# A change to a kernel

A Trainium2 kernel in Tile. Each change is traced through the code before it is run; then its result is given, and at the end why.

## The kernel

This version passes the check below. Parts that the changes do not touch are left out, as marked.

~~~python
# ... lines 1 to 5 stand in the diff
from concourse._compat import with_exitstack
from concourse.masks import make_identity
F32 = mybir.dt.float32
U32 = mybir.dt.uint32
AF = mybir.ActivationFunctionType
ALU = mybir.AluOpType
AX = mybir.AxisListType
PSUM = bass.MemoryType.PSUM
P = 128
D = 256
# ... lines 16 to 21 stand in the diff
LOWEST = -3.0e38
PH, PK, PT = 8, 64, 10
PS = 13
HS = PH * PS
NHI, NLO = 128, 32
# ... lines 27 to 35 stand in the diff
    nc = tc.nc
    B = a["x"].shape[0]
    NT = 2 * B
    CAP = B * S
    serial = [0]
    def T(pool, shape, tag, dt=F32, bufs=None):
        serial[0] += 1
        return pool.tile(shape, dt, tag=tag, name=f"{tag}_{serial[0]}", bufs=bufs)
    def pool(stack, name, bufs=1, space=None):
        kw = {} if space is None else {"space": space}
        return stack.enter_context(tc.tile_pool(name=name, bufs=bufs, **kw))
    cst = pool(ctx, "cst")
    xt = []
    for b in range(B):
        t = T(cst, [P, 2, D], f"x{b}")
        nc.sync.dma_start(t, a["x"][b].rearrange("(t p) d -> p t d", p=P))
        xt.append(t)
    ident = T(cst, [P, P], "ident")
    make_identity(nc, ident)
    colv = T(cst, [P, N_COLV], "colv")
# ... lines 56 to 63 stand in the diff
    nc.vector.memset(eps, EPS)
    mv = T(cst, [P, NT, 2], "mv")
    rstd = T(cst, [P, NT], "rstd")
    def col(c, n=1):
        return colv[:, c : c + n]
    def row(c, n):
        return rowv[:, c : c + n]
    def layernorm_stats(wk):
        for i in range(NT):
            st = T(wk, [P, 6], "bnst")
            nc.vector.bn_stats(st, xt[i // 2][:, i % 2, :])
            nc.vector.bn_aggr(mv[:, i, :], st)
        std = T(wk, [P, NT], "std")
        nc.scalar.activation(std, mv[:, :, 1], AF.Sqrt, bias=eps)
        nc.vector.reciprocal(rstd, std)
    def normalized(wk, b):
        xn = T(wk, [P, 2, D], "xn")
        for t in range(2):
            i = 2 * b + t
            nc.vector.tensor_scalar(
# ... lines 84 to 89 stand in the diff
            for t in range(2):
                nc.tensor.transpose(pt[:, dc, t, :], xn[:, t, dc * P : (dc + 1) * P], ident)
        nc.scalar.copy(dst, pt.rearrange("p c t n -> p c (t n)"))
    def project(o, w, c0, n, rhs, stop=True):
        for dc in range(2):
            nc.tensor.matmul(o, lhsT=w[:, dc, c0 : c0 + n], rhs=rhs[:, dc, :], start=dc == 0, stop=stop and dc == 1)
    def project_rows(o, xT, tok, w, c0, n, bias=None):
        nr = o.shape[0]
        if bias is not None:
            nc.tensor.matmul(o, lhsT=ones[:, 0:nr], rhs=bias, start=True, stop=False)
        for dc in range(2):
# ... lines 101 to 285 stand in the diff
        ps = pool(st, "ps3", 2, PSUM)
        ps2 = pool(st, "big3", 2, PSUM)
        NC = 16
        L = 4
        STEPS = NLO // L
        NA, NB = 2 * PT, (PT - 2) * 3
        def route(u, res):
            b, t = divmod(u, 2)
            xn = T(wk, [P, D], "xn")
            nc.scalar.activation(
                xn, xt[b][:, t, :], AF.Identity, bias=shift[:, u : u + 1], scale=rstd[:, u : u + 1]
            )
            pt = T(ps, [P, 2, P], "t1")
            for dc in range(2):
                nc.tensor.transpose(pt[:, dc, :], xn[:, dc * P : (dc + 1) * P], ident)
            xnT = T(wk, [P, 2, P], "xnT", bufs=5)
            nc.scalar.copy(xnT, pt)
            pq = T(ps2, [P, 4, P], "big")
            for c in range(4):
                project(pq[:, c, :], wq, c * P, P, xnT)
            qT = T(wk, [P, 4, P], "qT")
            for c in range(4):
                nc.scalar.activation(qT[:, c, :], pq[:, c, :], AF.Identity, bias=col(C_PBQ + c))
            sc = T(wk, [P, 2 * PH, PK], "sc", bufs=2)
            for c in range(0, 4, 2):
                pS = T(ps2, [P, 2, 2 * P], "big")
                for k in range(2):
                    nc.tensor.matmul(pS[:, k, :], lhsT=qT[:, c + k, :], rhs=keys12, start=True, stop=True)
                nc.scalar.copy(sc[:, 4 * c : 4 * c + 8, :].rearrange("p (c n) k -> p c (n k)", c=2), pS)
            yield
            v = T(wk, [P, 2 * PH, 16], "v")
            vi = T(wk, [P, 2 * PH, 16], "vi", U32)
            for g in range(2 * PH):
                scratch = T(wk, [P, PK], "scratch", bufs=2)
                nc.vector.max(out=v[:, g, 0:8], in_=sc[:, g, :])
                nc.vector.max_index(out=vi[:, g, 0:8], in_max=v[:, g, 0:8], in_values=sc[:, g, :])
                nc.vector.match_replace(
                    out=scratch, in_to_replace=v[:, g, 0:8], in_values=sc[:, g, :], imm_value=LOWEST
# ... lines 324 to 346 left out
            bv = T(wk, [P, PH, 16], "bv")
# ... lines 348 to 366 left out
            X = T(wk, [P, 3, PH, NA + NB], "X")
# ... lines 368 to 396 left out
        def turned(slots):
            pt = T(ps, [HS, 3, P], "t1")
            for i in range(3):
                nc.tensor.transpose(pt[:, i, :], slots[:, i].rearrange("p h s -> p (h s)"), ident)
            wij = T(wk, [HS, 3, P], "wij", bufs=2)
            nc.scalar.copy(wij, pt)
            return wij
# ... lines 404 to 434 left out
        def dense(acc, xnT, gate, s, held):
            if s < STEPS:
# ... lines 437 to 439 left out
                hg = T(wk, [NHI, L, P], "hg", bufs=4)
                nc.scalar.activation(hg, ph, AF.Gelu)
                nc.gpsimd.tensor_tensor(hg, hg, gate[:, s * L : (s + 1) * L, :], ALU.mult)
                held.append(hg)
            if s >= LAG:
                hg = held.pop(0)
                for i in range(L):
                    l = (s - LAG) * L + i
                    nc.tensor.matmul(acc, lhsT=hg[:, i, :], rhs=w_up[:, l, :], start=l == 0, stop=l == NLO - 1)
        nc.sync.dma_start(out[CAP : CAP + P, :], a["zeros"][0:P, 0:D])
        for r in range(0, NE * CAP, 8 * P):
            nc.sync.dma_start(rows[r : r + 8 * P, :], a["zeros"])
        layernorm_stats(wk)
        shift = T(w3, [P, NT], "shift")
        nc.vector.scalar_tensor_tensor(shift, mv[:, :, 0], -1.0, rstd, ALU.mult, ALU.mult)
        routed = spreading = summing = None
        with tc.manual_schedule(engines={mybir.EngineType.PE}):
            for v in range(NT + 3):
                res = {}
                routing = route(v, res) if v < NT else iter(())
                if spreading is not None:
                    gate = T(wk, [NHI, NLO, P], "gate", bufs=2)
                if summing is not None:
                    acc = T(ps2, [P, D], "acc")
                    held = []
                next(routing, None)
                for s in range(STEPS):
                    if summing is not None:
                        dense(acc, summing[0], summing[1], s, held)
                    if spreading is not None:
                        spread(gate, spreading[1], s)
                    next(routing, None)
                    if s == 2 and routed is not None:
                        wij = turned(routed["slots"])
                for _ in routing:
                    pass
                if summing is not None:
                    for s in range(STEPS, STEPS + LAG):
                        dense(acc, summing[0], summing[1], s, held)
                    b, t = divmod(v - 3, 2)
                    nc.vector.tensor_add(xt[b][:, t, :], xt[b][:, t, :], acc)
# ... lines 481 to 536 stand in the diff
        nc.vector.tensor_reduce(bsum, row(R_SC, 3), AX.X, ALU.add)
        for b in range(B):
            cx = T(wk, [NQ, D], "cx")
            nc.sync.dma_start(cx, a["ctx"][b])
            cT = T(wk, [P, 2, NQ], "cT")
            nc.sync.dma_start(cT, a["ctxT"][b].rearrange("(c p) q -> p c q", p=P))
            qc = T(wk, [P, 2, NQ], "qc")
            for dc in range(2):
                nc.vector.tensor_scalar(
                    qc[:, dc, :], cT[:, dc, :], col(C_WCQ + dc), col(C_WC + dc), ALU.mult, ALU.add
                )
            pr = T(ps, [1, NQ], "row")
            for dc in range(2):
                nc.tensor.matmul(pr, lhsT=col(C_WQ + dc), rhs=cT[:, dc, :], start=dc == 0, stop=dc == 1)
            qrow = T(wk, [1, NQ], "qrow")
            nc.vector.tensor_scalar(qrow, pr, bsum, None, ALU.add)
            xn = normalized(wk, b)
            xcat = T(wk, [P, 8, S], "xcat")
            transposed(ps, xn, xcat[:, 0:2, :])
            nm = T(wk, [P, 2], "nm")
            aT = T(wk, [NQ, 2, P], "aT")
            for t in range(2):
                p_s = T(ps, [P, NQ], "t2")
                project_rows(p_s, xcat, slice(t * P, (t + 1) * P), qc, 0, NQ, qrow)
                nc.vector.tensor_reduce(nm[:, t : t + 1], p_s, AX.X, ALU.max, negate=True)
                e = T(wk, [P, NQ], "e")
                z = T(wk, [P, 1], "z")
                nc.scalar.activation(e, p_s, AF.Exp, bias=nm[:, t : t + 1], accum_out=z)
                nc.vector.reciprocal(z, z)
                nc.vector.tensor_scalar(e, e, z, None, ALU.mult)
                pt = T(ps, [NQ, P], "t1")
                nc.tensor.transpose(pt, e, ident)
                nc.scalar.copy(aT[:, t, :], pt)
            pc = T(ps, [P, 2, S], "t2")
            for dc in range(2):
                nc.tensor.matmul(
                    pc[:, dc, :],
                    lhsT=cx[:, dc * P : (dc + 1) * P],
# ... lines 575 to 590 left out
            pb = T(ps, [P, 2], "row")
# ... lines 592 to 619 left out
    TS = 2 * P
    NTL = 2 * CAP // TS + NE - 1
    with ExitStack() as st:
        w6 = pool(st, "w6")
        ws = pool(st, "ws", 2)
        wk = pool(st, "wk6", 2)
        s6 = st.enter_context(ExitStack())
        ps = pool(s6, "ps6", 2, PSUM)
# ... lines 628 to 631 left out
        def iota(shape, tag, step, base=0, by_row=0):
            t = T(w6, [P, shape], tag)
            nc.gpsimd.iota(
                t, pattern=[[step, shape]], base=base, channel_multiplier=by_row, allow_small_or_imprecise_dtypes=True
# ... lines 636 to 687 left out
        pr = T(ps, [P, 2, NT, NE], "rank", bufs=1)
# ... lines 689 to 780 left out
        for i in range(NT):
            pt = T(ps, [NE, P], "t1")
# ... lines 783 to 792 left out
        ps = pool(st, "ps7", 2, PSUM)
        for j in range(NTL):
# ... lines 795 to 797 left out
            w1 = wt[:, 0 : 2 * FF].rearrange("p (c f) -> p c f", c=2)
# ... lines 799 to 801 left out
            pt = T(ps, [P, 2, 2, P], "t1")
            for h in range(2):
# ... lines 804 to 823 left out
                to = T(wk, [P, 1], f"to{h}", bufs=3)
                nc.vector.scalar_tensor_tensor(
                    to, xg[:, R_TOKEN : R_TOKEN + 1], spare, real[:, j, h : h + 1], ALU.subtract, ALU.mult
                )
                toi = T(wk, [P, 1], f"toi{h}", U32, bufs=3)
                nc.vector.tensor_add(toi, to, spare)
                ids.append(toi)
                share.append(sh)
            xT = T(wk, [P, 2, TS], "xT")
            nc.scalar.copy(xT, pt.rearrange("p c t n -> p c (t n)"))
            hT = T(wk, [P, FF // P, TS], "hT")
            for fc in range(FF // P):
                ph = T(ps, [P, TS], "h")
                project(ph, w1, fc * P, P, xT)
                nc.scalar.activation(hT[:, fc, :], ph, AF.Relu, bias=b1[:, fc : fc + 1])
            for h in range(2):
                y = T(ps, [P, D], "y")
                for fc in range(FF // P):
                    nc.tensor.matmul(
                        y,
                        lhsT=hT[:, fc, h * P : (h + 1) * P],
                        rhs=w2[:, fc, :],
                        start=fc == 0,
                        stop=fc == FF // P - 1,
                    )
                ys = T(wk, [P, D], f"ys{h}", bufs=3)
                nc.vector.tensor_scalar(ys, y, share[h][:, 0:1], None, ALU.mult)
                nc.gpsimd.indirect_dma_start(
                    out=out[:, :],
                    out_offset=bass.IndirectOffsetOnAxis(ap=ids[h], axis=0),
                    in_=ys,
                    in_offset=None,
                    compute_op=ALU.add,
                )
def arrays_of(np, v):
    f = np.float32
    def cols(u):
        return np.asarray(u).reshape(-1, P).T
    def rows(*us):
        return np.concatenate([np.asarray(u).reshape(1, -1) for u in us], axis=1)
# ... lines 864 to 870 stand in the diff
            r = hh * 64 + half * 32
# ... lines 872 to 882 stand in the diff
        "ctx": ctx,
# ... lines 884 to 894 stand in the diff
        "rowv": rows(
# ... lines 896 to 918 stand in the diff
                np.asarray(v["L1_ffn_W1"]).reshape(NE, 2, P, FF).transpose(0, 2, 1, 3).reshape(NE, P, -1),
                np.asarray(v["L1_ffn_b1"]).reshape(NE, FF // P, P).transpose(0, 2, 1),
                np.asarray(v["L1_ffn_W2"]).reshape(NE, FF // P, P, D).transpose(0, 2, 1, 3).reshape(NE, P, -1),
            ],
            axis=2,
        ),
        "m_wr": np.asarray(v["L1_ffn_Wr"]),
        "zeros": np.zeros((8 * P, RW), f),
        "m_b2": np.asarray(v["L1_ffn_b2"]),
    }
    return {n: np.ascontiguousarray(u) for n, u in arrays.items()}
def kernel(**inputs):
    import numpy as np
    import concourse.bacc as bacc
    from concourse.bass_utils import run_bass_kernel_spmd
    arrays = arrays_of(np, inputs)
    nc = bacc.Bacc("TRN2", target_bir_lowering=False, num_devices=1)
    aps = {
        n: nc.dram_tensor(f"in_{n}", u.shape, mybir.dt.from_np(u.dtype), kind="ExternalInput").ap()
        for n, u in arrays.items()
    }
    shape = arrays["x"].shape
    n = shape[0] * shape[1]
    out = nc.dram_tensor("out_y", (n + P, D), F32, kind="ExternalOutput").ap()
    with tile.TileContext(nc) as tc:
        tile_decoder(tc, aps, out)
    r = run_bass_kernel_spmd(nc, [{f"in_{n}": u for n, u in arrays.items()}], core_ids=[0])
    return r.results[0]["out_y"][:n].reshape(shape)
~~~

## The check

Each version is built for the chip and then run in the instruction-level simulator with its race detector on. The run must end, and the outputs must be finite and agree with the reference within bounds. A version can fail by a data race, a semaphore race, a deadlock, NaN or inf, wrong values, a read of memory that it has not written, or a refusal by the build. The simulator fills memory that was never written with NaN and refuses most reads of bytes that still belong to an earlier tile. Tile gives a tile its slot at its first write; tiles of one tag take their slots in the order in which the code first writes them, while other ready work may be reordered; a deadlock over slots is found when the kernel is built.

## Change 1, to the kernel above

~~~diff
--- before.py
+++ after.py
@@ -1,5 +1,6 @@
 import math
 from contextlib import ExitStack
+from itertools import zip_longest
 import concourse.bass as bass
 import concourse.tile as tile
 from concourse import mybir
@@ -16,6 +17,7 @@
 S = 256
 NH = 16
 DH = 16
+HG, HR = 4, 32
 NQ = 120
 EPS = 1e-5
 NEG = -1.0e30
@@ -27,9 +29,9 @@
 NE, FF = 8, 1024
 R_W, R_FIRST, R_TOKEN, RW = 256, 258, 259, 260
 WX = 2 * FF + FF // P + FF // P * D
-C_XBQ, C_XBK, C_PBQ, C_ABQ, C_OCR, C_ABK, C_WCQ, C_WC, C_WQ = 0, 2, 4, 8, 10, 12, 14, 16, 18
+C_XBQ, C_XBK, C_PBQ, C_ABQ, C_OCR, C_ABK, C_XBV, C_ABV, C_WCQ, C_WC, C_WQ = 0, 4, 8, 12, 16, 20, 24, 26, 28, 30, 32
 N_COLV = C_WQ + 2
-R_XBV, R_XBO, R_ABV, R_ABO, R_BL, R_BR, R_SC = 0, 256, 512, 768, 1024, 1280, 1288
+R_XBO, R_ABO, R_BL, R_BR, R_SC = 0, 256, 512, 768, 776
 N_ROWV = R_SC + 3
 @with_exitstack
 def tile_decoder(ctx: ExitStack, tc: tile.TileContext, a: dict, out: bass.AP, last: int = 6):
@@ -56,8 +58,6 @@
     nc.scalar.dma_start(colv, a["colv"])
     rowv = T(cst, [1, N_ROWV], "rowv")
     nc.scalar.dma_start(rowv, a["rowv"])
-    hmask = T(cst, [P, 8], "hmask")
-    nc.scalar.dma_start(hmask, a["hmask"])
     ones = T(cst, [1, P], "ones")
     nc.vector.memset(ones, 1.0)
     eps = T(cst, [P, 1], "eps")
@@ -84,6 +84,17 @@
                 xn[:, t, :], xt[b][:, t, :], mv[:, i, 0:1], rstd[:, i : i + 1], ALU.subtract, ALU.mult
             )
         return xn
+    def fresh(wk, b, group=4):
+        if b % group == 0:
+            ts = range(2 * b, 2 * (b + group))
+            for i in ts:
+                st = T(wk, [P, 6], "bnst")
+                nc.vector.bn_stats(st, xt[i // 2][:, i % 2, :])
+                nc.vector.bn_aggr(mv[:, i, :], st)
+            std = T(wk, [P, 2 * group], "std")
+            nc.scalar.activation(std, mv[:, ts.start : ts.stop, 1], AF.Sqrt, bias=eps)
+            nc.vector.reciprocal(rstd[:, ts.start : ts.stop], std)
+        return normalized(wk, b)
     def transposed(ps, xn, dst):
         pt = T(ps, [P, 2, 2, P], "t1")
         for dc in range(2):
@@ -101,185 +112,319 @@
             nc.tensor.matmul(
                 o, lhsT=xT[:, dc, tok], rhs=w[:, dc, c0 : c0 + n], start=bias is None and dc == 0, stop=dc == 1
             )
-    def by_head(kbd, kT):
-        n = kT.shape[2]
-        for g in range(2):
-            nc.gpsimd.tensor_tensor(
-                kbd[:, g, :, 0:n],
-                kT[:, g, :].unsqueeze(1).to_broadcast([P, 8, n]),
-                hmask.unsqueeze(2).to_broadcast([P, 8, n]),
-                ALU.mult,
-            )
-    def attend(wk, ps, ps2, qT, kbd, vp, keys, masks, w, c_out, bias, b):
-        for qt in range(2):
-            nk = keys(qt)
-            kts = [(k0, min(P, nk - k0)) for k0 in range(0, nk, P)]
-            hs = 8 // len(kts)
-            ncol = P * len(kts)
-            o = T(ps, [P, NH, DH + 1], "t2")
-            for h0 in range(0, NH, hs):
-                sc = T(ps2, [P, hs, ncol], "sc")
-                hb = hs // 2
-                for i in range(2):
-                    g, hg = divmod(h0 + i * hb, 8)
-                    m = masks(qt)
-                    nc.tensor.matmul(
-                        sc[:, i * hb : (i + 1) * hb, 0:nk],
-                        lhsT=qT[:, g, qt * P : (qt + 1) * P],
-                        rhs=kbd[:, g, hg : hg + hb, 0:nk],
-                        start=True,
-                        stop=m is None,
+    def run(stages, n):
+        with tc.manual_schedule(engines={mybir.EngineType.PE}):
+            for v in range(n + len(stages) - 1):
+                going = [stage(v - i) for i, stage in enumerate(stages) if 0 <= v - i < n]
+                held = {}
+                while going:
+                    for g in list(going):
+                        if g in held:
+                            continue
+                        try:
+                            step = next(g)
+                        except StopIteration:
+                            going.remove(g)
+                            continue
+                        if step is not None:
+                            held[g] = step
+                    if held and (len(held) == 2 or len(going) == len(held)):
+                        for pair in zip_longest(*(mms for mms, _ in held.values())):
+                            for mm in pair:
+                                if mm is not None:
+                                    mm()
+                        for _, after in held.values():
+                            after()
+                        held = {}
+    class Attention:
+        def __init__(self, pools, prepare, kts, causal=None, band=None, qbias=None, w=None, brow=None):
+            self.wk, self.ps, self.psa, self.psb = pools
+            self.prepare_, self.kts, self.causal, self.band = prepare, kts, causal, band
+            self.qbias, self.w, self.brow = qbias, w, brow
+            self.c = {}
+        def stages(self):
+            return [self.prepare, self.maxima, self.weigh, self.finish]
+        def prepare(self, b):
+            self.c[b] = {}
+            yield from self.prepare_(b, self.c[b])
+        def turned(self, dst, src, bias=None):
+            for gp in range(0, HG, 2):
+                pt = T(self.ps, [P, 2, 2, P], "t1")
+                for g in range(2):
+                    for t in range(2):
+                        h = HG * (gp + g)
+                        nc.tensor.transpose(
+                            pt[:, g, t, :], src[:, t, h : h + HG, :].rearrange("p h r -> p (h r)"), ident
+                        )
+                pf = pt.rearrange("p g t n -> p g (t n)")
+                if bias is None:
+                    nc.scalar.copy(dst[:, gp : gp + 2, :], pf)
+                else:
+                    for g in range(2):
+                        nc.scalar.activation(
+                            dst[:, gp + g, :], pf[:, g, :], AF.Identity, bias=bias[:, gp + g : gp + g + 1]
+                        )
+                yield
+        def scores(self, sc, lhs, ls, rhs, rs, g0, ng, rp):
+            def one(r, g):
+                rows_ = slice(HR * (rp + r), HR * (rp + r + 1))
+                nc.tensor.matmul(
+                    sc[0 : ls.stop - ls.start, r, g, 0 : rs.stop - rs.start],
+                    lhsT=lhs[rows_, g0 + g, ls],
+                    rhs=rhs[rows_, g0 + g, rs],
+                    start=True,
+                    stop=True,
+                )
+            return [lambda r=r, g=g: one(r, g) for g in range(ng) for r in range(2)]
+        def maxima(self, b):
+            c, wk = self.c[b], self.wk
+            if "kT" not in c:
+                c["kT"] = T(wk, [P, HG, S], "kT", bufs=3)
+                yield from self.turned(c["kT"], c["k"])
+            qT = T(wk, [P, HG, S], "qT")
+            yield from self.turned(qT, c["q"], self.qbias)
+            for qt in range(2):
+                qs = slice(qt * P, (qt + 1) * P)
+                nk = sum(kn for k0, kn, q0 in self.kts if q0 < (qt + 1) * P)
+                ng = 4 if nk <= P else 2
+                for g0 in range(0, HG, ng):
+                    for rp in (0, 2):
+                        sc = T(self.psa, [P, 2, ng, 512 // ng], "sa")
+                        mms = self.scores(sc, qT, qs, c["kT"], slice(0, nk), g0, ng, rp)
+                        to = c["q"][:, qt, HG * g0 : HG * (g0 + ng), DH].rearrange("p (g r) -> p r g", r=HG)
+                        to = to[:, rp : rp + 2, :]
+                        def after(sc=sc, to=to, nk=nk, ng=ng):
+                            if self.causal is None:
+                                nc.vector.tensor_reduce(to, sc[:, :, :, 0:nk], AX.X, ALU.max)
+                                return
+                            own = T(wk, [P, 2, ng, P], "own", bufs=1)
+                            for r in range(2):
+                                nc.vector.tensor_tensor(
+                                    own[:, r],
+                                    sc[:, r, :, nk - P : nk],
+                                    self.causal.unsqueeze(1).to_broadcast([P, ng, P]),
+                                    ALU.add,
+                                )
+                            if nk == P:
+                                nc.vector.tensor_reduce(to, own, AX.X, ALU.max)
+                                return
+                            m = T(wk, [P, 2, 2, ng], "m2")
+                            nc.vector.tensor_reduce(m[:, 0], sc[:, :, :, 0 : nk - P], AX.X, ALU.max)
+                            nc.vector.tensor_reduce(m[:, 1], own, AX.X, ALU.max)
+                            nc.vector.tensor_tensor(to, m[:, 0], m[:, 1], ALU.max)
+                        yield mms, after
+        def weigh(self, b):
+            c, wk = self.c[b], self.wk
+            qmT = T(wk, [P, HG, S], "qmT")
+            yield from self.turned(qmT, c["q"], self.qbias)
+            c["pT"] = {}
+            per = max(512 // (S - q0) for k0, kn, q0 in self.kts)
+            for gp in range(0, HG, per):
+                for kt in reversed(range(len(self.kts))):
+                    k0, kn, q0 = self.kts[kt]
+                    nq = S - q0
+                    ng = 512 // nq
+                    for g0 in range(gp, gp + per, ng):
+                        for rp in (2, 0):
+                            sc = T(self.psb, [P, 2, ng, nq], "sb")
+                            mms = self.scores(sc, c["kT"], slice(k0, k0 + kn), qmT, slice(q0, S), g0, ng, rp)
+                            pT = T(wk, [P, 2, ng, nq], "pT", bufs=self.pbufs)
+                            for g in range(ng):
+                                c["pT"][kt, g0 + g, rp] = pT, g
+                            def after(sc=sc, pT=pT, kt=kt, kn=kn, ng=ng):
+                                nc.scalar.activation(pT[0:kn], sc[0:kn], AF.Exp, scale=1.0 / math.sqrt(DH))
+                                if self.causal is not None:
+                                    own = pT[:, :, :, 0:P]
+                                    nc.gpsimd.affine_select(
+                                        own, own, pattern=[[0, 2], [0, ng], [1, P]], compare_op=ALU.is_ge, fill=0.0,
+                                        base=0, channel_multiplier=-1,
+                                    )
+                                if self.band is not None:
+                                    q1, n = self.band[kt]
+                                    for r in range(2):
+                                        own = pT[:, r, :, q1 : q1 + n]
+                                        nc.gpsimd.tensor_tensor(
+                                            own, own, self.bandf[:, kt, 0:n].unsqueeze(1).to_broadcast([P, ng, n]),
+                                            ALU.mult,
+                                        )
+                            yield mms, after
+        def finish(self, b):
+            c, wk, ps = self.c[b], self.wk, self.ps
+            oS = T(wk, [P, HG, S], "oS", bufs=1)
+            for g0 in range(0, HG, 2):
+                oT = T(ps, [P, 2, S], "t2")
+                for g in range(2):
+                    for qt in range(2):
+                        kts = [kt for kt in range(len(self.kts)) if self.kts[kt][2] <= qt * P]
+                        for kt in kts:
+                            k0, kn, q0 = self.kts[kt]
+                            for r in range(HG):
+                                pT, i = c["pT"][kt, g0 + g, r // 2 * 2]
+                                nc.tensor.matmul(
+                                    oT[HR * r : HR * (r + 1), g, qt * P : (qt + 1) * P],
+                                    lhsT=c["v"][0:kn, kt, HG * (g0 + g) + r, :],
+                                    rhs=pT[0:kn, r % 2, i, qt * P - q0 : (qt + 1) * P - q0],
+                                    start=kt == kts[0],
+                                    stop=kt == kts[-1],
+                                )
+                    yield
+                nc.scalar.copy(oS[:, g0 : g0 + 2, :], oT)
+                yield
+            for t in range(2):
+                ts = slice(t * P, (t + 1) * P)
+                o = T(ps, [P, NH, HR], "t2")
+                for g in range(HG):
+                    nc.tensor.transpose(
+                        o[:, HG * g : HG * (g + 1), :].rearrange("p h r -> p (h r)"), oS[:, g, ts], ident
                     )
-                    if m is not None:
-                        k0, add = m
-                        n = add.shape[1]
-                        nc.tensor.matmul(
-                            sc[:, i * hb : (i + 1) * hb, k0 : k0 + n],
-                            lhsT=ident,
-                            rhs=add.unsqueeze(1).to_broadcast([P, hb, n]),
-                            start=False,
-                            stop=True,
-                        )
-                mx = T(wk, [P, hs], "mx")
-                nc.vector.tensor_reduce(mx, sc[:, :, 0:nk], AX.X, ALU.max)
-                pr = T(wk, [P, hs, ncol], "pr")
-                nc.vector.tensor_tensor(
-                    pr[:, :, 0:nk], sc[:, :, 0:nk], mx.unsqueeze(2).to_broadcast([P, hs, nk]), ALU.subtract
-                )
-                nc.scalar.activation(pr[:, :, 0:nk], pr[:, :, 0:nk], AF.Exp, scale=1.0 / math.sqrt(DH))
-                blocks = [(h, j, k0, kn) for h in range(hs) for j, (k0, kn) in enumerate(kts)]
-                for q0 in range(0, len(blocks), 4):
-                    pt = T(ps, [P, 4, P], "t1")
-                    kp = kts[0][1]
-                    for i, (h, j, k0, kn) in enumerate(blocks[q0 : q0 + 4]):
-                        nc.tensor.transpose(pt[0:kn, i, :], pr[:, h, k0 : k0 + kn], ident)
-                    pT = T(wk, [P, 4, P], "pT")
-                    (nc.scalar.copy if q0 else nc.vector.tensor_copy)(pT[0:kp], pt[0:kp])
-                    for i, (h, j, k0, kn) in enumerate(blocks[q0 : q0 + 4]):
-                        nc.tensor.matmul(
-                            o[:, h0 + h, :],
-                            lhsT=pT[0:kn, i, :],
-                            rhs=vp[0:kn, j, h0 + h, :],
-                            start=j == 0,
-                            stop=j == len(kts) - 1,
-                        )
-            rs = T(wk, [P, NH], "rs")
-            nc.vector.reciprocal(rs, o[:, :, DH])
-            ao = T(wk, [P, NH, DH], "ao")
-            nc.vector.tensor_tensor(ao, o[:, :, 0:DH], rs.unsqueeze(2).to_broadcast([P, NH, DH]), ALU.mult)
-            aof = ao.rearrange("p h d -> p (h d)")
-            pt = T(ps, [P, 2, P], "t1")
-            for c in range(2):
-                nc.tensor.transpose(pt[:, c, :], aof[:, c * P : (c + 1) * P], ident)
-            aoT = T(wk, [P, 2, P], "aoT")
-            nc.scalar.copy(aoT, pt)
-            y = T(ps, [P, D], "t2")
-            project_rows(y, aoT, slice(0, P), w, c_out, D, bias)
-            nc.vector.tensor_add(xt[b][:, qt, :], xt[b][:, qt, :], y)
-    def value_tiles(wk, kts):
-        vps = []
-        for i in range(2):
-            vp = T(wk, [P, kts, NH, DH + 1], f"vp{i}")
-            nc.vector.memset(vp, 1.0)
-            vps.append(vp)
-        return vps
+                rs = T(wk, [P, NH], "rs")
+                nc.vector.reciprocal(rs, o[:, :, DH])
+                ao = T(wk, [P, NH, DH], "ao")
+                nc.vector.tensor_tensor(ao, o[:, :, 0:DH], rs.unsqueeze(2).to_broadcast([P, NH, DH]), ALU.mult)
+                c["ao", t] = ao
+                yield
+            for t in range(2):
+                aof = c["ao", t].rearrange("p h d -> p (h d)")
+                pt = T(ps, [P, 2, P], "t2")
+                for k in range(2):
+                    nc.tensor.transpose(pt[:, k, :], aof[:, k * P : (k + 1) * P], ident)
+                aoT = T(wk, [P, 2, P], "aoT")
+                nc.scalar.copy(aoT, pt)
+                c["aoT", t] = aoT
+                yield
+            for t in range(2):
+                y = T(ps, [P, D], "t2")
+                project_rows(y, c["aoT", t], slice(0, P), self.w, 0, D, self.brow)
+                nc.vector.tensor_add(xt[b][:, t, :], xt[b][:, t, :], y)
+                yield
+            del self.c[b]
+    def ringed(pool_, shape, tag, n, value):
+        ring = []
+        for i in range(n):
+            t = T(pool_, shape, f"{tag}{i}")
+            nc.gpsimd.memset(t, value)
+            ring.append(t)
+        return ring
+    def folded(st_pool, ps, w, bv, bo):
+        pb = T(ps, [1, D], "t1")
+        for c in range(2):
+            nc.tensor.matmul(pb, lhsT=col(bv + c), rhs=w[:, c, :], start=c == 0, stop=c == 1)
+        r = T(st_pool, [1, D], "brow")
+        nc.vector.tensor_add(r, pb, row(bo, D))
+        return r
     def done():
         for b in range(B):
             nc.sync.dma_start(out[b * S : (b + 1) * S, :].rearrange("(t p) d -> p t d", p=P), xt[b])
     rows = T(pool(ctx, "dr", 1, bass.MemoryType.DRAM), [NE * CAP, RW], "rows")
-    s3w = ctx.enter_context(ExitStack())
-    pw = pool(s3w, "pw")
-    w_dn = T(pw, [P, 2, NLO, NHI], "w_dn")
-    w_up = T(pw, [P, NLO, D], "w_up")
     with ExitStack() as st:
         w1 = pool(st, "w1")
-        wa = T(w1, [P, 2, 5 * D], "wa")
+        wa = T(w1, [P, 2, 3 * D], "wa")
         nc.sync.dma_start(wa, a["l0a_w"].rearrange("(c p) e -> p c e", p=P))
         wo = T(w1, [P, 2, D], "wo")
         nc.sync.dma_start(wo, a["l0a_wo"].rearrange("(c p) e -> p c e", p=P))
-        rope = T(w1, [P, 2, S], "rope")
+        rope = T(w1, [P, 2, 3, DH // 2], "rope")
         nc.scalar.dma_start(rope, a["rope"])
         causal = T(w1, [P, P], "causal")
         nc.scalar.dma_start(causal, a["causal"])
-        wx = T(w1, [P, 2, 4 * D], "wx")
+        wx = T(w1, [P, 2, 5 * D], "wx")
         nc.sync.dma_start(wx, a["l0x_w"].rearrange("(c p) e -> p c e", p=P))
-        vps = value_tiles(w1, 2)
-        for dc in range(2):
-            nc.sync.dma_start(w_dn[:, dc], a["p_dn"][dc * P : (dc + 1) * P])
-        nc.sync.dma_start(w_up, a["p_up"])
+        ks = ringed(w1, [P, 2, NH, HR], "k", 2, 0.0)
+        for t in ks:
+            nc.vector.memset(t[:, :, :, DH : DH + 1], -1.0)
+        qs = ringed(w1, [P, 2, NH, HR], "q", 3, 0.0)
+        vs = ringed(w1, [P, 2, NH, HR], "v", 4, 1.0)
         wk = pool(st, "wk1", 2)
         ps = pool(st, "ps1", 2, PSUM)
-        ps2 = pool(st, "sc1", 2, PSUM)
-        layernorm_stats(wk)
-        for b in range(B):
+        ps2 = pool(st, "sc1", 1, PSUM)
+        pools = (wk, ps, ps2, ps2)
+        half = DH // 2
+        def self_prepare(b, c):
             xnT = T(wk, [P, 2, S], "xnT")
-            transposed(ps, normalized(wk, b), xnT)
-            heads = []
-            for which in range(2):
-                hT = T(wk, [P, 2, S], "kT" if which == 0 else "qT")
-                for g in range(2):
-                    pp = T(ps, [P, 2, S], "t2")
-                    for sw in range(2):
-                        project(pp[:, sw, :], wa, (2 * which + sw) * D + g * P, P, xnT)
-                    rt = T(wk, [P, 2, S], "rt")
-                    nc.vector.tensor_tensor(rt, pp, rope, ALU.mult)
-                    nc.gpsimd.tensor_tensor(hT[:, g, :], rt[:, 0, :], rt[:, 1, :], ALU.add)
-                heads.append(hT)
-            kT, qT = heads
-            kbd = T(wk, [P, 2, 8, S], "kbd")
-            by_head(kbd, kT)
-            vp = vps[b % 2]
-            pv = T(ps, [P, 2, D], "t2")
-            for t in range(2):
-                project_rows(pv[:, t, :], xnT, slice(t * P, (t + 1) * P), wa, 4 * D, D)
-            for t in range(2):
-                nc.scalar.copy(vp[:, t, :, 0:DH], pv[:, t, :].rearrange("p (h d) -> p h d", h=NH))
-            attend(
-                wk, ps, ps2, qT, kbd, vp,
-                keys=lambda qt: (qt + 1) * P,
-                masks=lambda qt: (qt * P, causal),
-                w=wo, c_out=0, bias=None, b=b,
-            )
-        if last == 1:
-            return done()
-        layernorm_stats(wk)
-        for b in range(B):
+            transposed(ps, fresh(wk, b), xnT)
+            yield
+            k, q, v = c["k"], c["q"], c["v"] = ks[b % 2], qs[b % 3], vs[b % 4]
+            for t in range(2):
+                ts = slice(t * P, (t + 1) * P)
+                pp = T(ps, [P, 2 * NH, 2, half], "t1")
+                project_rows(pp.rearrange("p h s d -> p (h s d)"), xnT, ts, wa, 0, 2 * D)
+                ra = T(wk, [P, 2 * NH, 2, half], "ra", bufs=1)
+                rb = T(wk, [P, 2 * NH, 2, half], "rb", bufs=1)
+                nc.vector.tensor_tensor(
+                    ra.rearrange("p h s d -> p (h s) d"),
+                    pp.rearrange("p h s d -> p (h s) d"),
+                    rope[:, t, 0:1, :].to_broadcast([P, 4 * NH, half]),
+                    ALU.mult,
+                )
+                for s in range(2):
+                    nc.vector.tensor_tensor(
+                        rb[:, :, s, :],
+                        pp[:, :, 1 - s, :],
+                        rope[:, t, 1 + s : 2 + s, :].to_broadcast([P, 2 * NH, half]),
+                        ALU.mult,
+                    )
+                for i, to in enumerate((k, q)):
+                    hs = slice(i * NH, (i + 1) * NH)
+                    nc.gpsimd.tensor_tensor(
+                        to[:, t, :, 0:DH],
+                        ra[:, hs].rearrange("p h s d -> p h (s d)"),
+                        rb[:, hs].rearrange("p h s d -> p h (s d)"),
+                        ALU.add,
+                    )
+                yield
+            pv = T(ps, [P, 2, D], "t1")
+            for t in range(2):
+                project_rows(pv[:, t, :], xnT, slice(t * P, (t + 1) * P), wa, 2 * D, D)
+            nc.scalar.copy(v[:, :, :, 0:DH], pv.rearrange("p t (h d) -> p t h d", h=NH))
+            yield
+        def cross_prepare(b, c):
             cT = T(wk, [P, 2, NQ], "cT")
             nc.sync.dma_start(cT, a["ctxT"][b].rearrange("(c p) q -> p c q", p=P))
-            pk = T(ps, [P, 2, P], "t2")
-            kT = T(wk, [P, 2, NQ], "kTx")
-            for g in range(2):
+            xnT = T(wk, [P, 2, S], "xnT")
+            transposed(ps, fresh(wk, b), xnT)
+            yield
+            q, v = c["q"], c["v"] = qs[(b + B) % 3], vs[(b + B) % 4]
+            pq = T(ps, [P, 2, D], "t1")
+            for t in range(2):
+                project_rows(pq[:, t, :], xnT, slice(t * P, (t + 1) * P), wx, 0, D)
+            nc.scalar.copy(q[:, :, :, 0:DH], pq.rearrange("p t (h d) -> p t h d", h=NH))
+            yield
+            pk = T(ps, [P, HG, P], "t1")
+            c["kT"] = T(wk, [P, HG, S], "kT", bufs=3)
+            for g in range(HG):
                 project(pk[:, g, 0:NQ], wx, D + g * P, P, cT)
-            for g in range(2):
-                nc.scalar.activation(kT[:, g, :], pk[:, g, 0:NQ], AF.Identity, bias=col(C_XBK + g))
-            kbd = T(wk, [P, 2, 8, S], "kbd")
-            by_head(kbd, kT)
-            pv = T(ps, [P, D], "t2")
-            project_rows(pv[0:NQ], cT, slice(0, NQ), wx, 2 * D, D, row(R_XBV, D))
-            vp = vps[b % 2]
-            nc.scalar.copy(vp[0:NQ, 0, :, 0:DH], pv[0:NQ].rearrange("p (h d) -> p h d", h=NH))
-            xnT = T(wk, [P, 2, S], "xnT")
-            transposed(ps, normalized(wk, b), xnT)
-            pq = T(ps, [P, 2, S], "t2")
-            qT = T(wk, [P, 2, S], "qT")
-            for g in range(2):
-                project(pq[:, g, :], wx, g * P, P, xnT)
-            for g in range(2):
-                nc.scalar.activation(qT[:, g, :], pq[:, g, :], AF.Identity, bias=col(C_XBQ + g))
-            attend(
-                wk, ps, ps2, qT, kbd, vp,
-                keys=lambda qt: NQ,
-                masks=lambda qt: None,
-                w=wx, c_out=3 * D, bias=row(R_XBO, D), b=b,
-            )
+            for g in range(HG):
+                nc.scalar.activation(c["kT"][:, g, 0:NQ], pk[:, g, 0:NQ], AF.Identity, bias=col(C_XBK + g))
+            yield
+            pv = T(ps, [P, D], "t1")
+            project_rows(pv[0:NQ], cT, slice(0, NQ), wx, 3 * D, D)
+            nc.scalar.copy(v[0:NQ, 0, :, 0:DH], pv[0:NQ].rearrange("p (h d) -> p h d", h=NH))
+            yield
+        wxo = wx[:, :, 4 * D : 5 * D]
+        layers = [
+            Attention(pools, self_prepare, [(0, P, 0), (P, P, P)], causal=causal, w=wo),
+            Attention(
+                pools, cross_prepare, [(0, NQ, 0)], qbias=col(C_XBQ, HG), w=wxo,
+                brow=folded(w1, ps, wxo, C_XBV, R_XBO),
+            ),
+        ]
+        for layer in layers:
+            layer.pbufs = 10
+        def both(i):
+            return lambda v: layers[v // B].stages()[i](v % B)
+        run([both(i) for i in range(4)], 2 * B)
     if last == 2:
         return done()
     with ExitStack() as st:
         w3 = pool(st, "w3")
+        w_dn = T(w3, [P, 2, NLO, NHI], "w_dn")
+        w_up = T(w3, [P, NLO, D], "w_up")
         wq = T(w3, [P, 2, PH * PK], "wq")
         nc.sync.dma_start(wq, a["p_wq"].rearrange("(c p) e -> p c e", p=P))
         keys12 = T(w3, [P, 2 * P], "keys12")
         nc.sync.dma_start(keys12, a["p_keys"])
+        for dc in range(2):
+            nc.sync.dma_start(w_dn[:, dc], a["p_dn"][dc * P : (dc + 1) * P])
+        nc.sync.dma_start(w_up, a["p_up"])
         iota = T(w3, [P, PK], "iota")
         nc.gpsimd.iota(iota, pattern=[[1, PK]], base=0, channel_multiplier=0, allow_small_or_imprecise_dtypes=True)
         wk = pool(st, "wk3", 1)
@@ -481,56 +626,61 @@
                 summing = (spreading[0], gate) if spreading is not None else None
                 spreading = (routed["xnT"], wij) if routed is not None else None
                 routed = res if v < NT else None
-    s3w.close()
     if last == 3:
         return done()
     with ExitStack() as st:
         w4 = pool(st, "w4")
-        wa = T(w4, [P, 2, 4 * D], "wa")
-        nc.sync.dma_start(wa, a["l1a_w"].rearrange("(c p) e -> p c e", p=P))
-        band = T(w4, [P, 2, S], "band")
-        nc.scalar.dma_start(band, a["band"])
         wl = T(w4, [P, 8, D], "wl")
         nc.sync.dma_start(wl, a["l1x_w"].rearrange("(c p) e -> p c e", p=P))
-        qb = T(w4, [P, 2], "qb")
-        nc.vector.tensor_add(qb, col(C_ABQ, 2), col(C_OCR, 2))
-        vps = value_tiles(w4, 2)
-        wk = pool(st, "wk4", 2)
         s4 = st.enter_context(ExitStack())
+        w5 = pool(s4, "w5")
+        wa = T(w5, [P, 2, 5 * D], "wa")
+        nc.sync.dma_start(wa, a["l1a_w"].rearrange("(c p) e -> p c e", p=P))
+        NBD = P + 2
+        bandf = T(w5, [P, 2, NBD], "bandf")
+        nc.scalar.dma_start(bandf, a["band"])
+        nc.scalar.activation(bandf, bandf, AF.Exp)
+        qb = T(w5, [P, HG], "qb")
+        nc.vector.tensor_add(qb, col(C_ABQ, HG), col(C_OCR, HG))
+        qs = ringed(w5, [P, 2, NH, HR], "q", 3, 0.0)
+        vs = ringed(w5, [P, 2, NH, HR], "v", 4, 1.0)
+        wk = pool(s4, "wk4", 2)
         ps = pool(s4, "ps4", 2, PSUM)
-        ps2 = pool(s4, "sc4", 2, PSUM)
-        layernorm_stats(wk)
-        for b in range(B):
+        ps2 = pool(s4, "sc4", 1, PSUM)
+        def band_prepare(b, c):
             xnT = T(wk, [P, 2, S], "xnT")
-            transposed(ps, normalized(wk, b), xnT)
-            heads = []
-            for which in range(2):
-                hT = T(wk, [P, 2, S], "kT" if which else "qT")
-                pp = T(ps, [P, 2, S], "t2")
+            transposed(ps, fresh(wk, b), xnT)
+            yield
+            q, v = c["q"], c["v"] = qs[b % 3], vs[b % 4]
+            pq = T(ps, [P, 2, D], "t1")
+            for t in range(2):
+                project_rows(pq[:, t, :], xnT, slice(t * P, (t + 1) * P), wa, 0, D)
+            nc.scalar.copy(q[:, :, :, 0:DH], pq.rearrange("p t (h d) -> p t h d", h=NH))
+            yield
+            c["kT"] = T(wk, [P, HG, S], "kT", bufs=3)
+            for g0 in range(0, HG, 2):
+                pk = T(ps, [P, 2, S], "t1")
                 for g in range(2):
-                    project(pp[:, g, :], wa, which * D + g * P, P, xnT)
+                    project(pk[:, g, :], wa, D + (g0 + g) * P, P, xnT)
                 for g in range(2):
-                    bias = col(C_ABK + g) if which else qb[:, g : g + 1]
-                    nc.scalar.activation(hT[:, g, :], pp[:, g, :], AF.Identity, bias=bias)
-                heads.append(hT)
-            qT, kT = heads
-            kbd = T(wk, [P, 2, 8, S], "kbd")
-            by_head(kbd, kT)
-            vp = vps[b % 2]
-            pv = T(ps, [P, 2, D], "t2")
-            for t in range(2):
-                project_rows(pv[:, t, :], xnT, slice(t * P, (t + 1) * P), wa, 2 * D, D, row(R_ABV, D))
-            for t in range(2):
-                nc.scalar.copy(vp[:, t, :, 0:DH], pv[:, t, :].rearrange("p (h d) -> p h d", h=NH))
-            attend(
-                wk, ps, ps2, qT, kbd, vp,
-                keys=lambda qt: S,
-                masks=lambda qt: (0, band[:, 0, 0 : P + 2]) if qt == 0 else (P - 2, band[:, 1, P - 2 : S]),
-                w=wa, c_out=3 * D, bias=row(R_ABO, D), b=b,
-            )
+                    nc.scalar.activation(c["kT"][:, g0 + g, :], pk[:, g, :], AF.Identity, bias=col(C_ABK + g0 + g))
+                yield
+            pv = T(ps, [P, 2, D], "t1")
+            for t in range(2):
+                project_rows(pv[:, t, :], xnT, slice(t * P, (t + 1) * P), wa, 3 * D, D)
+            nc.scalar.copy(v[:, :, :, 0:DH], pv.rearrange("p t (h d) -> p t h d", h=NH))
+            yield
+        wao = wa[:, :, 4 * D : 5 * D]
+        layer = Attention(
+            (wk, ps, ps2, ps2), band_prepare, [(0, P, 0), (P, P, 0)], band=((0, NBD), (P - 2, NBD)), qbias=qb, w=wao,
+            brow=folded(w5, ps, wao, C_ABV, R_ABO),
+        )
+        layer.bandf, layer.pbufs = bandf, 14
+        run(layer.stages(), B)
         s4.close()
         if last == 4:
             return done()
+        wk = pool(st, "wk5", 2)
         ps = pool(st, "ps5", 2, PSUM)
         layernorm_stats(wk)
         bsum = T(w4, [1, 1], "bsum")
@@ -864,7 +1014,16 @@
     x, ctx = np.asarray(v["x"]), np.asarray(v["ctx_1024"])
     w = np.asarray(v["L0_attn_W_KQV"]).T
     k, q, val = w[:, 0:D], w[:, D : 2 * D], w[:, 2 * D : 3 * D]
-    swap = np.arange(D) ^ 1
+    order = np.arange(D).reshape(NH, DH // 2, 2).transpose(0, 2, 1).reshape(-1)
+    def by_rows(u, behind=0.0):
+        u = np.asarray(u)
+        r = np.zeros((*u.shape[:-1], NH, HR), f)
+        r[..., 0:DH] = u.reshape(*u.shape[:-1], NH, DH)
+        r[..., DH] = behind
+        return r.reshape(*u.shape[:-1], NH * HR)
+    def qkvo(layer):
+        w = [np.asarray(v[f"{layer}_W{n}"]).T for n in "qkvo"]
+        return np.concatenate([w[0], by_rows(w[1]), w[2], w[3]], axis=1)
     keys = np.zeros((P, 2 * P), f)
     for hh in range(2):
         for half, name in enumerate(("L0_ffn_K1", "L0_ffn_K2")):
@@ -872,11 +1031,11 @@
             keys[r : r + 32, 2 * r : 2 * r + PK] = np.asarray(v[name]).T
     inv = (f(1.0) / f(10000.0) ** (np.arange(0, DH, 2, dtype=f) / f(DH))).astype(f)
     freqs = np.arange(S, dtype=f)[:, None] * inv[None, :]
-    of = (np.arange(P) % DH) // 2
-    sign = np.where(np.arange(P) % 2 == 0, f(-1.0), f(1.0))[:, None]
-    rope = np.stack([np.cos(freqs).T[of], sign * np.sin(freqs).T[of]], axis=1).astype(f)
+    rope = np.stack([np.cos(freqs), -np.sin(freqs), np.sin(freqs)], axis=1).astype(f)
+    rope = rope.reshape(2, P, 3, DH // 2).transpose(1, 0, 2, 3)
     near = np.abs(np.arange(S)[:, None] - np.arange(S)[None, :]) <= 2
-    band = np.where(near, f(0.1) * f(4.0), f(0.0)).astype(f).reshape(2, P, S).transpose(1, 0, 2)
+    band = np.where(near, f(0.1), f(0.0)).astype(f)
+    band = np.stack([band[0:P, 0 : P + 2], band[P:S, P - 2 : S]], axis=1)
     tri = np.arange(P)[None, :] > np.arange(P)[:, None]
     arrays = {
         "x": x,
@@ -884,11 +1043,16 @@
         "ctxT": ctx.transpose(0, 2, 1),
         "colv": np.concatenate(
             [
-                cols(v[n])
-                for n in (
-                    "L0_xattn_bq", "L0_xattn_bk", "L0_ffn_bq", "L1_attn_bq", "L1_attn_ocr_bias", "L1_attn_bk",
-                    "L1_xattn_w_cq", "L1_xattn_w_c", "L1_xattn_w_q",
-                )
+                cols(by_rows(v["L0_xattn_bq"])),
+                cols(by_rows(v["L0_xattn_bk"], -1.0)),
+                cols(v["L0_ffn_bq"]),
+                cols(by_rows(v["L1_attn_bq"])),
+                cols(by_rows(v["L1_attn_ocr_bias"])),
+                cols(by_rows(v["L1_attn_bk"], -1.0)),
+                *(
+                    cols(v[n])
+                    for n in ("L0_xattn_bv", "L1_attn_bv", "L1_xattn_w_cq", "L1_xattn_w_c", "L1_xattn_w_q")
+                ),
             ],
             axis=1,
         ),
@@ -896,23 +1060,22 @@
             *(
                 v[n]
                 for n in (
-                    "L0_xattn_bv", "L0_xattn_bo", "L1_attn_bv", "L1_attn_bo", "L1_xattn_b_l", "L1_ffn_br",
+                    "L0_xattn_bo", "L1_attn_bo", "L1_xattn_b_l", "L1_ffn_br",
                     "L1_xattn_b_cq", "L1_xattn_b_c", "L1_xattn_b_q",
                 )
             )
         ),
-        "hmask": (np.arange(P)[:, None] // DH == np.arange(8)[None, :]).astype(f),
         "rope": rope,
         "causal": np.where(tri, f(NEG), f(0.0)).astype(f),
         "band": band,
-        "l0a_w": np.concatenate([k, k[:, swap], q, q[:, swap], val], axis=1),
+        "l0a_w": np.concatenate([k[:, order], q[:, order], val], axis=1),
         "l0a_wo": np.asarray(v["L0_attn_W_O"]).T,
-        "l0x_w": np.concatenate([np.asarray(v[f"L0_xattn_W{n}"]).T for n in "qkvo"], axis=1),
+        "l0x_w": qkvo("L0_xattn"),
         "p_wq": np.asarray(v["L0_ffn_Wq"]),
         "p_keys": keys,
         "p_dn": np.asarray(v["L0_ffn_W_down"])[: NHI * NLO].reshape(2, 32, 2, NLO, D).transpose(4, 3, 0, 2, 1).reshape(D, NLO, NHI),
         "p_up": np.asarray(v["L0_ffn_W_up"])[: NHI * NLO].reshape(2, 32, 2, NLO, D).transpose(0, 2, 1, 3, 4).reshape(NHI, NLO, D),
-        "l1a_w": np.concatenate([np.asarray(v[f"L1_attn_W{n}"]).T for n in "qkvo"], axis=1),
+        "l1a_w": qkvo("L1_attn"),
         "l1x_w": np.asarray(v["L1_xattn_W_l"]).T,
         "m_w": np.concatenate(
             [
~~~

### Trace

1. Hunks in order.
 - Import of `zip_longest`; `HG, HR = 4, 32`.
 - New column and row offsets; `hmask` goes.
 - `fresh` takes statistics for four batches.
 - `by_head`, `attend` and `value_tiles` give way to `run`, `Attention`, `ringed` and `folded`.
 - Layer 0 self and cross attention become one pipeline over tags t1, t2, sa, sb, kT, qT, qmT, pT and rings k, q, v.
 - `w_dn`/`w_up` move into `w3`.
 - The band layer uses the same class; pools `w5` and `wk5` are new.
 - Host arrays are re-laid.

2. Layout of constants. `by_rows` makes 16·32 = 512 values, so `cols` gives 4 columns: XBQ 0-3, XBK 4-7, PBQ 8-11, ABQ 12-15, OCR 16-19, ABK 20-23. The two-column ones then start at 24, 26, 28, 30 and 32, and N_COLV is 34. The `rowv` order bo, bo, b_l, br, scalars gives 0, 256, 512, 768, 776. `qkvo` is 256+512+256+256 = 1280 = 5D, with q at 0, k at D, v at 3D and o at 4D, as the code indexes it. All agree.

3. PSUM. In `ps1`, t1 and t2 are at most 512 fp32, two slots each: 4 banks. `sa` is [P,2,ng,512/ng], 4 KiB, and `sb` likewise, one slot each: 4 more. The total is 8 of 8. Does `folded` add one? It uses tag "t1" at [1,D], so no.

4. Row tiles. `rows_ = slice(HR * (rp + r), ...)` puts each matmul in a 32-row tile, with several in flight. The Trainium skill says writes from different row tiles into one bank collide. In `sc[..., r, g, ...]`, r selects a 2 KiB half, so each bank sees one row tile per pass. With `sa` and `sb` paired, four row tiles use four banks. The next pass puts rp=2 into the banks rp=0 used, but with one slot it waits until `after` has read the tile. Start partitions 0/32/64/96 are legal.

5. Accumulation bits in `finish`. `oT` is one bank. Four r values write quadrants 0-3, different column tiles, which the skill allows in one bank. For a given g and qt, quadrant r gets kt0 with start, then kt1 where there is one, the last of them with stop, before the next group in that quadrant starts. `first_mm` clears bank × quadrant only, so no open group is cleared.

6. The max trick. k carries -1 in column DH and the row max is put into q's column DH, so `weigh` sees s - m. Question: the q ring is reused every third item and only `0:DH` is rewritten, so the old maximum c is still in column DH when `maxima` runs. Then sc = s - c, the stored value is m - c, and `weigh` gives s - m + c. That is a constant per query row; it scales numerator and the ones-column denominator alike and cancels in `ao`. Overflow would need (s - m + c)/4 above about 88, improbable for scores of normalized inputs. Columns 17-31 stay zero by the ring memset and zero weights.

7. Ring lifetimes. Prepare is at v, maxima at v+1, weigh at v+2, finish at v+3. k (2) is read at v+1 and rewritten at v+2. q (3) is last read at v+2 and rewritten at v+3. v (4) is read at v+3 and rewritten at v+4. Cross continues with `(b + B) % 3` and `% 4`. Tile orders the reuses.

8. Slots against the fixed PE order. Self `weigh` makes 2 (kt=1) + 4 (kt=0) = 6 pT tiles, with `pbufs` 10. In the trip with finish(b), weigh(b+1) takes 4 free ones; its fifth can take the slot of tile 3 or 4 (kt=0, g0=0), read last by finish at g0=0. Finish has issued those matmuls by its second `next`. Weigh spends two yields in `turned` and the fifth score comes in round 6 or later, so PE has those matmuls first. Band makes 8 of 14, the seventh likewise late enough. For kT at v=B, self B-2 (weigh), B-1 (maxima) and cross 0 (prepare) are live: 3 of 3, and B-3 was released at the trip before. t1 tiles are written and read between yields. `run` releases a lone held generator once `len(going) == len(held)`, so it ends.

9. Unwritten reads. Cross kT is written in `0:NQ` and read with nk = 120. sc and pT use `0:kn` throughout, and every g and r in `sc` is written before the exp reads. For self, nk is 128 (ng=4), then 256 (ng=2), which fills the regions reduced. v columns 16-31 hold 1.0.

10. Masks. `affine_select` keeps i - p ≥ 0, query at or after key, both for kt=0 (queries 0-127) and kt=1 (queries start at 128). The band multiplies by exp(0.1), equal to the old 0.4 added before the 1/4 scale; (0,130) and (126,130) match the host slices, and the band is symmetric. GpSimd touches only SBUF here.

11. Rope and folded bias. `order` puts evens then odds per head for k and q alike. rb takes the other half with -sin, then sin, giving x0·cos - x1·sin. Since weights sum to one, bv·Wo + bo in `brow` equals the removed value bias.

12. Statistics timing. `fresh` at cross b=0, trip v=B, reads xt[0..3]. Self finishes traced before that trip reach B-4. With B=8 these are 0..4, enough; at v=12 batches up to 7 are done. With B=4 only batch 0 would be done and the values would be wrong. Also B must divide by 4. B is not printed; "rank" in one bank allows up to 16. For 8 or more the order closes.

13. Space in phase 1 at B=8: constants about 20 KiB, w1 about 57 KiB, wk about 95 KiB with 40 KiB of pT; far under 208 KiB. Phase 3 holds the same `w_dn` and `w_up` as before. In phase 4, `s4.close()` frees wk4 and `wk5` is opened before `layernorm_stats(wk)`.

14. Weighing. No certain fault was found. The riskiest access is the four-batch statistics read in `fresh` across the layer seam; `going = [stage(v - i) ...]` with finish three trips behind closes it for B of 8 or more. The forecast is a pass, with wrong values as the remaining risk if B is 4.

Verdict before the run: it passes the check (chance of passing: 77 in 100).

### Result

The version produced NaN or inf.

~~~text
NonfiniteError: dt.float32@sb_4545_38458_set:[[1024, 128], [1, 1024]]_acted has 19575 nonfinite elements, 14.934539794921875%
~~~

## Trying a fix

Step 6 found this fault and discounted it: an item three places on exponentiates (s - m + c)/4. The message's 1024-wide, 128-partition activation output fits `pT`, and its irregular 19575 elements fit an overflow by stale c. Column `DH` must be zero before `maxima`, which all three prepares share.

~~~diff
--- before.py
+++ after.py
@@ -182,4 +182,5 @@
                 c["kT"] = T(wk, [P, HG, S], "kT", bufs=3)
                 yield from self.turned(c["kT"], c["k"])
+            nc.vector.memset(c["q"][:, :, :, DH : DH + 1], 0.0)
             qT = T(wk, [P, HG, S], "qT")
             yield from self.turned(qT, c["q"], self.qbias)
~~~

With the column cleared, `maxima` stores the true m and `weigh` gives at most zero for every permitted key. Tile orders the memset after the ring's last reader and before the transposes; no slot is added. The remaining risk is self attention: `Exp` runs before `affine_select`, so a future key far above the causal maximum can still overflow, and a statistics or value fault may have been hidden. Chance of passing: 66 in 100.

The patched version passed the check.

The pass confirms that clearing column `DH` before each maximum pass cures the fault for these inputs; the patched version was not run on a chip. It does not show in which layer the overflow arose, though the message's 128 partitions rule out cross attention, where `kn` is 120. The price is one small VectorE memset per item, redundant while a ring tile is still fresh. Exp before `affine_select` still covers future keys above the causal maximum: a place to mend for inputs with larger scores.

## Why change 1 failed

The rule comes from the code: `weigh` is safe for any scores only if column `DH` of q holds the true row maximum or a value near it, which here needs a zero there while `maxima` forms its scores. `ringed` gives that zero once, so it holds only for a tile's first use. Before the change, `attend` reduced `mx` from the scores, with any mask already added, and subtracted it directly, so no earlier item could enter. A chip would be harmed too, because the wrong shift is arithmetic in the code; the Trainium skill says exp overflows far positive.

The trace in hindsight. Step 6 derived "s - m + c" and then wrote "improbable for scores of normalized inputs". That was assumed: normalization bounds x, while q and k pass through weights whose scale is not printed. Cancellation in `ao` holds only if exp stays finite and the sum nonzero, which is exactly what subtracting the maximum is for.

The step rightly found that the stored value is m - c, but did not follow c_new = m - c_old along a ring slot: c can become strongly negative and underflow the whole row. The ring's `n` of 3, the `0:DH` writes and the `to` slice showed the lost stabilization before any run; the size of the overflow depends on inputs. Step 10 checked which keys `affine_select` keeps, but not that `AF.Exp` runs first, on keys outside m.

Step 14 accordingly ranked the wrong risk. Step 12's conditional fault, stale statistics if B is 4, lies in code that the patched version still has; B is not printed, so nothing shown settles it directly.

To carry over. When a reused ring tile carries a softmax maximum in a spare column, check that the old value is cleared, or otherwise kept out of the scores, before the next maximum is computed. A leftover shift that cancels algebraically still removes the overflow protection of exp.
